# A change to a kernel

A Trainium2 kernel in raw Bass. Each change is traced through the code before it is run; then its result is given, and at the end why.

## The inputs

From the reference program:

~~~python
kernel_name = 'mk_flamingo_gated_d4_seqx_r8_f17b95'
~~~

The reference program's inputs, by name, type and shape:

~~~text
x: float32 [16, 64, 128]
ctx_1024: float32 [16, 64, 128]
mask_BxS_ff1: float32 [16, 64]
mask_BxS2_ik0: int32 [16, 64]
g_xattn: float32 [4]
g_ffn: float32 [4]
L0_ffn_gate_w: float32 [8, 128]
L0_ffn_gate_b: float32 [8]
L0_ffn_w1: float32 [8, 128, 512]
L0_ffn_b1: float32 [8, 512]
L0_ffn_w2: float32 [8, 512, 128]
L0_ffn_b2: float32 [8, 128]
L1_xattn_wq: float32 [128, 128]
L1_xattn_bq: float32 [128]
L1_xattn_wk: float32 [128, 128]
L1_xattn_bk: float32 [128]
L1_xattn_wv: float32 [128, 128]
L1_xattn_bv: float32 [128]
L1_xattn_wo: float32 [128, 128]
L1_xattn_bo: float32 [128]
L1_ffn_Wg: float32 [8, 128]
L1_ffn_W1: float32 [8, 352, 128]
L1_ffn_W2: float32 [8, 128, 352]
L1_ffn_W3: float32 [8, 352, 128]
L2_xattn_Ws: float32 [128, 128]
L2_xattn_W: float32 [128, 128]
L2_xattn_w: float32 [128, 1]
L2_xattn_b: float32 [1, 128]
L2_xattn_Wcw: float32 [1, 128]
L2_xattn_bcw: float32 [1]
L2_xattn_Wcb: float32 [1, 128]
L2_xattn_bcb: float32 [1]
L2_ffn_Wg: float32 [16, 128]
L2_ffn_W1: float32 [16, 128, 128]
L2_ffn_b1: float32 [16, 128]
L2_ffn_W2: float32 [16, 128, 128]
L2_ffn_b2: float32 [16, 128]
L2_ffn_W3: float32 [16, 128, 128]
L2_ffn_b3: float32 [16, 128]
L3_xattn_W_q: float32 [128, 128]
L3_xattn_W_k: float32 [128, 128]
L3_xattn_W_v: float32 [128, 128]
L3_xattn_W_o: float32 [128, 128]
L3_ffn_shared_up: float32 [1, 128, 512]
L3_ffn_shared_down: float32 [1, 512, 128]
L3_ffn_routed_up: float32 [8, 128, 512]
L3_ffn_routed_down: float32 [8, 512, 128]
L3_ffn_router_w: float32 [128, 8]
~~~

## The kernel

This version passes the check below. Parts that the changes do not touch are left out, as marked.

~~~python
import itertools
from contextlib import ExitStack
import numpy as np
import concourse.bass as bass
from concourse import mybir
F32 = mybir.dt.float32
F32R = mybir.dt.float32r
BF16 = mybir.dt.bfloat16
I32 = mybir.dt.int32
ACT = mybir.ActivationFunctionType
ALU = mybir.AluOpType
AX = mybir.AxisListType.X
P = 128
B, S = 16, 64
T = B * S
TILES = T // P
HALF = T // 2
HT = TILES // 2
HEADS, HD = 16, 8
# ... lines 20 to 24 left out
    def __init__(self, layer, experts, hidden, gated, slots, topk, ahead, orders, routed=None):
        self.layer, self.experts, self.gated, self.slots, self.topk, self.ahead = layer, experts, gated, slots, topk, ahead
# ... lines 27 to 50 left out
        at = self.end[self.done(e, t) - 1] + quarters
# ... lines 52 to 58 left out
    def who(self, step, quarters, t=None):
# ... lines 60 to 72 left out
def bcast(ap, dim, count):
    shape = list(ap.shape)
    return ap.unsqueeze(dim).broadcast_to(shape[:dim] + [count] + shape[dim:])
def flamingo(nc, a, out):
    ctx = ExitStack()
    with ctx:
# ... lines 79 to 118 left out
        rope, hmask, rmask, perm = packed["rope"], packed["hmask"], packed["rmask"], packed["perm"]
# ... lines 120 to 129 left out
        mbias = sb("mbias", [P, 2, S])
# ... lines 131 to 134 left out
        gT = sb("gT", [16, T])
# ... lines 136 to 140 left out
        ps = ctx.enter_context(nc.psum_tensor("ps", [P, 8, 512], F32))
        kexp = work[:, 0:4 * T].rearrange("p (b h k) -> p b h k", b=B, h=4)
        q_rows = work[:, 4 * T:6 * T].rearrange("p (r t) -> p r t", r=2)
        s_sub = work[:, 8 * T:10 * T].rearrange("p (r c) -> p r c", r=2)
        p_exp, p_tr = y_g, g_sb
        k_raw = g_sb
        qT, aoT = xc, sq
        SCB = (2, 0)
        DOTS = (6, 5)
# ... lines 150 to 159 stand in the diff
        pairs = work[:, 0:12 * T].rearrange("p (r c) -> p r c", r=6)
        g_all = work[:, 4 * T:12 * T].rearrange("p (e t) -> p e t", e=8)
        g_half = work[:, 4 * T:12 * T].rearrange("p (e t) -> p e t", e=16)
        table = sb("table", [P, 1])
        h_part = [h_act[:, i // 2, (i % 2) * HALF:(i % 2 + 1) * HALF] for i in range(4)]
        h_part += [y_g[:, i // 2, (i % 2) * HALF:(i % 2 + 1) * HALF] for i in range(4)]
        values1 = vblk[0][:].rearrange("p b h c -> p (b h c)")
        h_part += [tile[:, i * HALF:(i + 1) * HALF] for tile, count in ((txt, 2), (kT[0], 2), (values1, 4)) for i in range(count)]
# ... lines 168 to 186 left out
        ln = {k: sem(f"ln_{k}") for k in ("mean", "xc", "sq", "var", "eps", "rstd", "bc", "n", "hi", "lo")}
        pre = {k: sem(f"pre_{k}") for k in ("kv", "scan", "proj", "k", "v", "vcp", "kcp", "txt", "txtcp", "uv", "uvcp", "uv_dram", "uv_in", "wo")}
        at = {k: sem(f"at_{k}") for k in ("q", "qT", "q_rows_lo", "q_rows_hi", "kexp", "sc", "max", "sub", "exp", "tr", "trcp", "pv", "ao", "aot", "aocp", "proj")}
        x2 = {k: sem(f"x2_{k}") for k in ("feat", "fb", "sumA", "sumB", "tanh", "dot", "soft", "exp", "wb", "tw", "d", "bc")}
        once = {k: sem(f"rt_{k}") for k in ("logit", "cur", "e", "w", "gtr", "gT", "rows")}
# ... lines 192 to 199 left out
        def linker(eng, s):
            count = [0]
            def link(ins):
                count[0] += 1
                ins.then_inc(s, 1)
                eng.wait_ge(s, count[0])
            return link
        def half(t):
            return slice(t * HALF, (t + 1) * HALF)
# ... lines 209 to 211 left out
        def nth(m, t=0):
            return m.layer + 1 + (t if m.layer == 2 else m.layer == 3)
# ... lines 214 to 224 left out
        def gates_through(m, e, t):
            return 2 * e + t + 1 if m.gated else e + 1
        def quarter(m, step):
            return m.begin[step] % 4
# ... lines 229 to 234 stand in the diff
        def sum_of(g, features, part=slice(0, 32)):
            b, f = g // 2, (g // 2) % (B // 2) * S + 32 * (g % 2)
            count = part.stop - part.start
            return (pairs[:, g % 6].rearrange("p (f s) -> p f s", s=S)[:, part], bcast(features[:, f + part.start:f + part.stop], 2, S),
                    bcast(txt[:, b * S:(b + 1) * S], 1, count))
# ... lines 240 to 243 left out
        def _(sp):
# ... lines 245 to 248 left out
            def load(m, e):
# ... lines 250 to 253 left out
                dst = w_f32[:, u * m.width:(u + 1) * m.width]
                src = a[f"w{m.layer}"][bass.ds(e, 1)].rearrange("e p w -> (e p) w")
                sp.dma_start(dst, src).then_inc(w_in[m.layer][u], 16)
            def load_up2(g):
                dst = (w_f32 if g < 2 else work)[:, (g % 2) * 8 * P:(g % 2 + 1) * 8 * P].rearrange("p (e w) -> p e w", e=4)
                sp.dma_start(dst, a["w2"][4 * g:4 * g + 4, :, 0:2 * P].rearrange("e p w -> p e w")).then_inc(w2_up_in[g], 16)
            def load_down2(g):
                dst = (w_f32[:, 8 * P:16 * P] if g == 0 else diag[:, :]).rearrange("p (e w) -> p e w", e=8)
                sp.dma_start(dst, a["w2"][8 * g:8 * g + 8, :, 2 * P:3 * P].rearrange("e p w -> p e w")).then_inc(w2_down_in[g], 16)
# ... lines 263 to 271 left out
            for m in MOES:
# ... lines 273 to 310 left out
                sp.wait_ge(once["gT"], nth(m))
                sp.dma_start(g_rows[m.layer], gT[0:m.routed, :]).then_inc(once["rows"], 16)
                sp.wait_ge(once["rows"], 16 * nth(m))
# ... lines 314 to 322 left out
        def _(pe):
            def keep_busy(count, bank):
                for _ in range(count):
                    pe.matmul(ps[:, bank], warm[:, 0:P], warm[:, :], start=True, stop=True)
            def norm_mean(j, t):
                if j:
                    pe.wait_ge(x_done[t], j)
                pe.matmul(ps[:, LNBANK[j, t][0]], cen_w, x[:, half(t)], start=True, stop=True).then_inc(ln["mean"], 1)
            def norm_var(j, t):
                pe.wait_ge(ln["sq"], 2 * j + t + 1)
                for i in range(HT):
                    c = t * HT + i
                    mm = pe.matmul(ps[:, LNBANK[j, t][1], i:i + 1], sq[:, c * P:(c + 1) * P], var_w[:, :], start=True, stop=True)
                mm.then_inc(ln["var"], 1)
            def norm_spread(j, t):
                pe.wait_ge(ln["rstd"], 2 * j + t + 1)
                if LNBANK[j, t][2] == LNBANK[j, t][0]:
                    pe.wait_ge(ln["xc"], 2 * j + t + 1)
                for i in range(HT):
                    c = t * HT + i
                    mm = pe.matmul(ps[:, LNBANK[j, t][2], i * P:(i + 1) * P], rstd[:, c:c + 1].broadcast_to([P, P]), ident, start=True, stop=True)
                mm.then_inc(ln["bc"], 1)
            def logits(m, t):
                E, bank = m.routed, 6 + (t if m.layer == 2 else 0)
                pe.wait_ge(ln["n"], 2 * (2 * m.layer + 1) + t + 1)
                for c in range(t * HT, (t + 1) * HT):
                    mm = pe.matmul(ps[:, bank, c * E:(c + 1) * E], n[:, c * P:(c + 1) * P], wg[m.layer], start=True, stop=True)
                mm.then_inc(once["logit"], 1)
            def norm_rest(j):
# ... lines 352 to 355 left out
                else:
                    keep_busy(2, 7)
                logits(MOES[j // 2], 0)
                norm_var(j, 1)
                pe.wait_ge(ln["xc"], 2 * j + 2)
            def prepare_keys(i, t, r):
                if i == 0 and t == 0:
                    pe.wait_ge(pre["vcp"], r + 1)
                if t == 1 and i == 0:
                    pe.wait_ge(pre["kcp"], r + 1)
                if i == 1:
# ... lines 367 to 373 stand in the diff
                if i == 0 and q >= 2:
                    pe.wait_ge(pre["kcp"], 4)
                    pe.wait_ge(pre["vcp"], q)
# ... lines 377 to 381 left out
                for b in range(4 * q, 4 * q + 4):
                    for h2 in range(2):
                        mm = pe.matmul(ps[h2 * S:(h2 + 1) * S, VBANK[i][q], (b % 4) * P:(b % 4 + 1) * P],
                                       ctxT[:, b * S:(b + 1) * S], w[:, 4], start=True, stop=True)
                mm.then_inc(pre["v"], 1)
# ... lines 387 to 390 left out
            def prepare_weighted():
                pe.wait_ge(x2["fb"], 1)
                for t in range(2):
                    mm = pe.matmul(ps[0:2, t], l2uvpad, ctxT[:, half(t)], start=True, stop=True)
                mm.then_inc(pre["uv"], 1)
            def queries(i, t):
# ... lines 397 to 409 stand in the diff
                for low in range(2):
                    cols = slice(256 * low, 256 * low + 256)
                    for top in range(2):
                        rows = slice(64 * top, 64 * top + 64)
                        for b in range(2):
                            c = p * P + b * S
                            mm = pe.matmul(ps[b * S:(b + 1) * S, SCB[p % 2] + top, cols], q_rows[rows, low, c:c + S],
                                           kexp[rows, 2 * p + b], start=True, stop=True)
                mm.then_inc(at["sc"], 1)
            def attention(i):
                w = (wqk1, wqk3)[i]
                base = PAIRS * i
                def turn(p):
                    g = base + p
                    pe.wait_ge(at["exp"], g + 1)
                    for hp in range(8):
                        if hp % 4 == 0 and g:
                            pe.wait_ge(at["trcp"], 2 * g - 1 + hp // 4)
                        mm = pe.transpose(ps[:, 4 + hp // 4, (hp % 4) * P:(hp % 4 + 1) * P],
                                          p_exp[:, p % 2, hp * P:(hp + 1) * P], ident)
                        if hp % 4 == 3:
                            mm.then_inc(at["tr"], 1)
                def values(p):
# ... lines 433 to 440 stand in the diff
                        for b in range(2):
                            mm = pe.matmul(ps[b * S:(b + 1) * S, 6, hp * 18:(hp + 1) * 18],
                                           p_tr[:, p % 2, hp * P + b * S:hp * P + (b + 1) * S],
                                           vblk[i][:, 2 * p + b, hp], start=True, stop=True)
                    mm.then_inc(at["pv"], 1)
                def turn_out(p):
                    g = base + p
                    pe.wait_ge(at["ao"], g + 1)
                    if g:
                        pe.wait_ge(at["aocp"], g)
                    pe.transpose(ps[:, 7, 0:P], ao[:, p % 2], ident).then_inc(at["aot"], 1)
                def project(t):
                    pe.wait_ge(at["aocp"], base + HT * (t + 1))
                    pe.wait_ge(pre["wo"], i + 1)
                    pe.matmul(ps[:, OBANK[t]], w[:, 5], aoT[:, half(t)], start=True, stop=True).then_inc(at["proj"], 1)
                if i == 0:
                    keep_busy(4, 4)
# ... lines 458 to 461 left out
                    keep_busy(2, 4)
                    norm_spread(2, 1)
                else:
                    scores(1, 0)
                    norm_mean(6, 1)
                    scores(1, 1)
                    norm_var(6, 1)
                    keep_busy(2, 4)
# ... lines 470 to 477 stand in the diff
                        project(0)
                    if p == PAIRS - 1:
                        norm_mean((3, 7)[i], 0)
                    values(p)
                    if p:
                        turn_out(p - 1)
                norm_var((3, 7)[i], 0)
                keep_busy(4, 1)
                turn_out(PAIRS - 1)
                keep_busy(2, 1)
                project(1)
                keep_busy(2, 1)
# ... lines 490 to 494 left out
            def features(t):
                pe.wait_ge(ln["n"], 2 * 4 + t + 1)
                for bank in sorted({FEAT[t], FEAT_COPY[t]}, reverse=True):
                    pe.matmul(ps[:, bank], l2w[:, 1], n[:, half(t)], start=True, stop=True).then_inc(x2["feat"], 1)
            def mask_dots(t):
                pe.wait_ge(in_pack["mask"], 16)
                pe.wait_ge(consts, 2)
                dots = ps[:, DOTS[t]].rearrange("p (f s) -> p f s", s=S)
                pe.matmul(dots, ident, bcast(mbias[:, 1], 1, 8), start=True, stop=False)
            def pair_sums():
                for g in range(2 * B):
# ... lines 506 to 540 left out
                    for q in range(4):
                        mm = pe.matmul(ps[32 * q:32 * q + 32, DOTS[g // B]], l2pad[:, 31 - g:63 - g],
                                       pairs[:, g % 6, q * 512:(q + 1) * 512], start=False, stop=(g % B == B - 1))
                    mm.then_inc(x2["dot"], 1)
            def moe(m, after={}):
                s, L = mo[m.layer], m.layer
                E = m.routed
# ... lines 548 to 550 left out
                def products(dst, e, lo, size, rows, hi, low, first=True, last=True):
                    passes = [(w_hi, hi), (w_hi, low), (w_lo, hi)]
                    for c, (wt, mv) in enumerate(passes):
                        for i in range(len(dst)):
                            mm = pe.matmul(dst[i], wap(wt, e, lo, size, rows), mv[i],
                                           start=(first and c == 0), stop=(last and c == 2))
                    return mm
                def up(step):
# ... lines 559 to 563 left out
                    if not m.gated:
# ... lines 565 to 568 left out
                        mm = products([ps[0:size, q + i] for i in range(len(halves_of(t)))], e, f, size, P,
# ... lines 570 to 575 left out
                    if L == 2:
                        for i in range(2):
                            hi, lo = (w[:, i * P:(i + 1) * P] for w in (up2_hi(e), up2_lo(e)))
                            dst = ps[:, 2 * sl + i]
                            pe.matmul(dst, hi, n_hi[:, half(t)], start=True, stop=False)
                            pe.matmul(dst, hi, n_lo[:, half(t)], start=False, stop=False)
                            mm = pe.matmul(dst, lo, n_hi[:, half(t)], start=False, stop=True)
                        mm.then_inc(s["hid"], 1)
                        return
                    f, size = m.chunks[k]
                    for i in range(2):
                        mm = products([ps[0:size, 2 * sl + i]], e, i * m.hidden + f, size, P, [n_hi[:, half(t)]], [n_lo[:, half(t)]])
                    mm.then_inc(s["hid"], 1)
                def down(step):
# ... lines 590 to 600 left out
                    if step == m.index(e, t)[0]:
                        if e == 1:
                            pe.wait_ge(once["gT"], nth(m))
# ... lines 604 to 613 left out
                def turn_gates(ts=(0, 1)):
                    pe.wait_ge(once["w"], nth(m, ts[0]))
                    w = route_view("w", E)
                    for t in ts:
                        for c in range(HT):
                            mm = pe.transpose(ps[0:E, 6 + t, c * P:(c + 1) * P], w[:, t * HT + c], ident)
                    mm.then_inc(once["gtr"], 1)
                def out_bias(t):
                    pe.wait_ge(once["gT"], nth(m, t))
                    pe.matmul(ps[:, 4 + t], packed["mb2out"][0:E, :], gT[0:E, half(t)], start=True, stop=False)
                def spread_gate(step):
                    e, _, t = m.steps[step]
                    if step == 1:
                        pe.wait_ge(once["e"], nth(m, 1))
                    if step >= 2:
                        pe.wait_ge(s["scaled"], step - 1)
                    pe.matmul(ps[:, 6 + step % 2], ident[0:E, e:e + 1].broadcast_to([E, P]), gT[0:E, half(t)], start=True, stop=True).then_inc(s["sel"], 1)
                if L == 2:
                    for g in pair_sums():
                        if g == 29:
                            pe.wait_ge(ln["lo"], 2 * L + 1)
                            up(0)
                        if g == 30:
# ... lines 637 to 647 stand in the diff
                    up(5)
                    norm_var(5, 1)
                    up(6)
                    up(7)
                    norm_spread(5, 1)
                    up(8)
                    up(9)
                    logits(m, 1)
                    up(10)
                    spread_gate(0)
                    up(11)
                    spread_gate(1)
                    for step in range(12, m.ahead):
                        up(step)
                elif L == 1:
                    pe.wait_ge(ln["lo"], 2 * L + 1)
# ... lines 664 to 668 left out
                    pe.wait_ge(ln["lo"], 2 * L + 2)
                else:
                    pe.wait_ge(ln["lo"], 2 * L + 1)
# ... lines 672 to 680 left out
                    pe.wait_ge(ln["lo"], 2 * L + 2)
                for step in range(m.total):
                    for later in range(m.ahead_of(step - 1), m.ahead_of(step)):
                        up(later)
                    down(step)
                    if L == 2 and step + 2 < SPREAD_BY_PE:
# ... lines 687 to 694 stand in the diff
                        prepare_values(0, 3)
                    if L != 2 and step == 5:
                        if L == 0:
                            pe.wait_ge(pre["vcp"], 4)
# ... lines 699 to 702 left out
            keep_busy(8, 7)
# ... lines 704 to 715 left out
            pe.wait_ge(ln["xc"], 2)
# ... lines 717 to 726 left out
            pe.wait_ge(pre["kcp"], 3)
            logits(MOES[0], 0)
            pe.wait_ge(ln["xc"], 4)
# ... lines 730 to 741 left out
        def _(act):
            def norm_square(j, t):
                act.wait_ge(ln["mean"], 2 * j + t + 1)
                act.activation(sq[:, half(t)], ps[:, LNBANK[j, t][0]], ACT.Square).then_inc(ln["sq"], 1)
            def norm_copy(j, t):
                act.copy(xc[:, half(t)], ps[:, LNBANK[j, t][0]]).then_inc(ln["xc"], 1)
            def norm_high(j, t):
                act.wait_ge(ln["n"], 2 * j + t + 1)
                act.copy(n_hi[:, half(t)], n[:, half(t)]).then_inc(ln["hi"], 1)
# ... lines 751 to 759 left out
            def copy_values(i, q):
# ... lines 761 to 763 left out
                for h2 in range(2):
                    rows = slice(64 * h2, 64 * h2 + 64)
                    src = ps[rows, VBANK[i][q]].rearrange("p (b h c d) -> p (b h) c d", b=4, h=8, c=2)[:, :, h2]
                    dst = vblk[i][rows, 4 * q:4 * q + 4].rearrange("p b h (c d) -> p (b h) c d", c=2)[:, :, h2, 0:8]
                    ins = act.copy(dst, src)
                ins.then_inc(pre["vcp"], 1)
            def copy_keys(i, t, r):
                act.wait_ge(pre["proj"], 4 * i + 2 * t + r + 1)
                dst, src = k_raw[:, r, half(t)], ps[:, KBANK[i][t, r]]
                if i == 0:
                    act.activation(dst, src, ACT.Identity, bias=abias[:, 2 + r:3 + r]).then_inc(pre["kcp"], 1)
                else:
                    act.copy(dst, src).then_inc(pre["kcp"], 1)
# ... lines 777 to 793 left out
            def first_weights(m, piece):
                last = MOES[m.layer - 1]
                if m.layer == 2:
                    act.wait_ge(mo[1]["h_used"], last.done(6))
                    split_hi_up(m, piece)
                    return
                if piece == 0:
# ... lines 801 to 808 stand in the diff
                    low_ready(act, MOES[2], 15, "u")
                src = kT[i][:, half(t)].rearrange("p (b k) -> p b k", k=S)
                ins = act.activation(kexp[:, 8 * t:8 * t + 8, h], src, ACT.Copy, scale=hmask[:, h:h + 1])
                if h == 3:
                    ins.then_inc(at["kexp"], 2)
            def attention(i):
                base = PAIRS * i
                def out_copy(p):
                    act.wait_ge(at["aot"], base + p + 1)
                    if i == 0:
                        ins = act.activation(aoT[:, p * P:(p + 1) * P], ps[:, 7, 0:P], ACT.Identity, bias=abias[:, 6:7])
# ... lines 820 to 822 left out
                if i == 0:
                    query_rows(0, 0)
                norm_square((2, 6)[i], 1)
                norm_copy((2, 6)[i], 1)
                for p in range(PAIRS):
                    act.wait_ge(at["sub"], base + p + 1)
# ... lines 829 to 836 stand in the diff
                        act.wait_ge(at["tr"], 2 * (base + p) + hh + 1)
                        if base + p >= 2:
                            act.wait_ge(at["pv"], base + p - 1)
# ... lines 840 to 851 left out
            def weights_tanh(t):
                act.wait_ge(x2["wb"], t + 1)
                for r in range(2):
                    ins = act.activation(stp[:, 2 + r], stp[:, r], ACT.Tanh, bias=l2b[:, 1 + r:2 + r])
                ins.then_inc(x2["tw"], 1)
            def pair_sums():
# ... lines 858 to 860 left out
                def first_tanh():
                    for part in range(2):
                        act.wait_ge(x2["sumA"], part + 1)
                        dst = pairs[:, 0, 1024 * part:1024 * part + 1024]
# ... lines 865 to 893 left out
            def first_routing():
                E = MOES[2].routed
                act.wait_ge(once["logit"], 2 * 2 + 1)
                act.activation(route_view("e", E)[:, 0:HT], ps[:, 6, 0:HT * E].rearrange("p (c e) -> p c e", e=E),
                               ACT.Exp, scale=-1.0).then_inc(once["e"], 1)
            def moe(m, after={}):
                s, L = mo[m.layer], m.layer
                E = m.routed
                def routing(t=0):
                    if L == 2:
                        act.wait_ge(once["logit"], 2 * m.layer + t + 1)
                        act.activation(route_view("e", E)[:, t * HT:(t + 1) * HT], ps[:, 6 + t, t * HT * E:(t + 1) * HT * E].rearrange("p (c e) -> p c e", e=E),
                                       ACT.Sigmoid).then_inc(once["e"], 1)
                    else:
                        act.wait_ge(once["cur"], (1, 2, 0, 3)[m.layer])
                        act.activation(route_view("e", E), route_view("cur", E), ACT.Tanh, scale=0.5).then_inc(once["e"], 1)
                def hidden(step):
                    e, k, t = m.steps[step]
                    act.wait_ge(s["hid"], step + 1)
                    if not m.gated:
# ... lines 914 to 916 left out
                        src = ps[:, q] if t is not None else ps[:, q:q + 2].rearrange("p a c -> p (a c)")
                        kw = {"bias": moe_bias[0][:, e, k:k + 1]} if L == 0 else {}
                        act.activation(places(h_act, m, step), src, ACT.Gelu, **kw).then_inc(s["act"], 1)
# ... lines 920 to 926 left out
                def high(step):
# ... lines 928 to 937 left out
                    src = h_part[step % 4][0:size]
                    act.copy(h_hi[0:size, (step % 4) // 2, half(step % 2)], src).then_inc(s["hi"], 1)
                def copy_gates(t=0):
                    act.wait_ge(once["gtr"], nth(m, t))
                    if L == 2:
                        act.copy(gT[0:E, half(t)], ps[0:E, 6 + t]).then_inc(once["gT"], 1)
                    else:
                        act.copy(gT[0:E, :], ps[0:E, 6:8].rearrange("p a c -> p (a c)")).then_inc(once["gT"], 1)
# ... lines 946 to 949 left out
                                split(m, e + m.slots)
                if L == 2:
                    copy_gates(0)
# ... lines 953 to 961 stand in the diff
                    for step in range(2, 5):
                        hidden(step)
                        split_hi_up(m, step + 6)
# ... lines 965 to 977 left out
                    for step in range(11, m.total):
                        hidden(step)
                        if step + 3 < 16:
# ... lines 981 to 988 stand in the diff
                                    expand_keys(1, t, 2 * (step - 23 - 5 * t) + h)
                    load_table(ACT.Exp)
                    norm_square(6, 0)
                    norm_copy(6, 0)
                    query_rows(1, 0)
# ... lines 994 to 1054 left out
        def _(dve):
            link = linker(dve, dve_link)
            def norm_eps(j, t):
                dve.wait_ge(ln["var"], 2 * j + t + 1)
                dve.tensor_scalar(var_eps[:, t * HT:(t + 1) * HT], ps[:, LNBANK[j, t][1], 0:HT], EPS, None, ALU.add).then_inc(ln["eps"], 1)
            def norm_out(j, t):
                dve.wait_ge(ln["bc"], 2 * j + t + 1)
                dve.wait_ge(ln["xc"], 2 * j + t + 1)
                dve.tensor_tensor(n[:, half(t)], xc[:, half(t)], ps[:, LNBANK[j, t][2]], ALU.mult).then_inc(ln["n"], 1)
# ... lines 1064 to 1076 stand in the diff
                if part == 0:
                    dve.wait_ge(pre["kcp"], 4 * i + 2 * t + 2)
                    link(dve.tensor_tensor(dst, by_cos, bcast(rope[:, 2], 1, 8), ALU.mult))
                elif part == 1:
                    link(dve.tensor_tensor(by_sin, by_sin, bcast(rope[:, 3], 1, 8), ALU.mult))
# ... lines 1082 to 1091 stand in the diff
                    g = base + p
                    dve.wait_ge(at["sc"], g + 1)
                    sc = ps[:, SCB[p % 2]:SCB[p % 2] + 2].rearrange("p a (h k) -> p (a h) k", k=S)
                    dve.tensor_reduce(mx[:, p % 2], sc, AX, ALU.max).then_inc(at["max"], 1)
# ... lines 1096 to 1098 left out
                    dve.tensor_tensor(s_sub[:, p % 2].rearrange("p (h k) -> p h k", k=S), sc, bcast(mx[:, p % 2], 2, S),
                                      ALU.subtract).then_inc(at["sub"], 1)
                def output(p):
# ... lines 1102 to 1107 left out
                    dve.tensor_tensor(ao[:, p % 2].rearrange("p (h d) -> p h d", d=HD), o[:, :, 0:HD], bcast(rsum[:, p % 2], 2, HD),
                                      ALU.mult).then_inc(at["ao"], 1)
                def update(t):
                    dve.wait_ge(at["proj"], 2 * i + t + 1)
                    bo = abias[:, 5:6] if i == 0 else 0.0
                    dve.scalar_tensor_tensor(x[:, half(t)], ps[:, OBANK[t]], bo, x[:, half(t)], ALU.add, ALU.add).then_inc(x_done[t], 1)
# ... lines 1114 to 1121 left out
                    soft(1)
                    norm_out(6, 1)
                query_rows(i, 1)
                for p in range(PAIRS):
# ... lines 1126 to 1131 stand in the diff
                update(1)
            t3 = h_act[:, 1, 512:1024].rearrange("p (f s) -> p f s", s=S)
            def dots(t):
                return ps[:, DOTS[t]].rearrange("p (f s) -> p f s", s=S)
            def softmax(t):
                dve.wait_ge(x2["dot"], B * (t + 1))
                link(dve.tensor_reduce(st2[:, 0], dots(t), AX, ALU.max))
                dve.tensor_tensor(dots(t), dots(t), bcast(st2[:, 0], 2, S), ALU.subtract).then_inc(x2["soft"], 1)
            def share(t):
# ... lines 1141 to 1149 stand in the diff
            def scale_rows(t):
                dve.wait_ge(x2["tw"], t + 1)
                rows = slice(t * P // 2, (t + 1) * P // 2)
                link(dve.tensor_scalar(stp[:, 0:2], stp[:, 2:4], tg[:, 2:3], None, ALU.mult))
                for r in range(2):
                    dve.tensor_tensor((diag, sq)[r][:, half(t)].rearrange("p (c f) -> p c f", f=8), bcast(perm[:, rows], 2, 8),
                                      bcast(stp[:, r], 1, P // 2), ALU.mult).then_inc(x2["d"], 1)
            def update(t):
                dve.wait_ge(x2["bc"], 2 * t + 1)
                link(dve.tensor_tensor(ps[:, ROWBANK[t][0]], n[:, half(t)], ps[:, ROWBANK[t][0]], ALU.mult))
                link(dve.tensor_tensor(x[:, half(t)], x[:, half(t)], ps[:, ROWBANK[t][0]], ALU.add))
                dve.wait_ge(x2["bc"], 2 * t + 2)
                dve.tensor_tensor(x[:, half(t)], x[:, half(t)], ps[:, ROWBANK[t][1]], ALU.add).then_inc(x_done[t], 1)
            def pair_sums():
# ... lines 1164 to 1169 left out
                def copy_value(q):
                    dve.wait_ge(pre["v"], 4 + q + 1)
                    for h2 in range(2):
                        rows = slice(64 * h2, 64 * h2 + 64)
                        src = ps[rows, VBANK[1][q]].rearrange("p (b h c d) -> p (b h) c d", b=4, h=8, c=2)[:, :, h2]
                        dst = vblk[1][rows, 4 * q:4 * q + 4].rearrange("p b h (c d) -> p (b h) c d", c=2)[:, :, h2, 0:8]
                        ins = dve.tensor_copy(dst, src)
                    ins.then_inc(pre["vcp"], 1)
                def copy_key(r):
                    dve.wait_ge(pre["proj"], 4 + r + 1)
                    dve.tensor_copy(k_raw[:, r, half(0)], ps[:, KBANK[1][0, r]]).then_inc(pre["kcp"], 1)
                for g in range(2 * B):
                    if g == 0:
                        dve.wait_ge(x2["feat"], 1)
                        dve.wait_ge(pre["txtcp"], 1)
                        for part in range(2):
                            dve.tensor_tensor(*sum_of(0, ps[:, FEAT[0]], slice(16 * part, 16 * part + 16)), ALU.add).then_inc(x2["sumA"], 1)
# ... lines 1187 to 1262 left out
                    link(dve.tensor_tensor(same, same, bcast(packed["before"], 1, c1 - c0), ALU.mult))
# ... lines 1264 to 1296 left out
            def finish(m, e, t):
                s, L = mo[m.layer], m.layer
                yy, xh = ps[:, acc_bank(m, e) + t], x[:, half(t)]
                dst = yy if L == 1 and t == 1 else y_g[:, e % 2, half(t)]
# ... lines 1301 to 1317 left out
            def moe(m, after={}, between={}):
                s, L = mo[m.layer], m.layer
                E = m.routed
# ... lines 1321 to 1328 left out
                def scale(step):
                    h = h_part[step % parts]
                    dve.wait_ge(s["mul"], step + 1)
                    if step < SPREAD_BY_PE:
                        dve.wait_ge(s["sel"], step + 1)
                        dve.tensor_tensor(h, h, ps[:, 6 + step % 2], ALU.mult).then_inc(s["scaled"], 1)
# ... lines 1335 to 1337 left out
                    dve.tensor_tensor(h, h, g_half[:, e], ALU.mult).then_inc(s["scaled"], 1)
                def low(step):
                    dve.wait_ge(s["hi"], step + 1)
                    if m.gated:
                        size = m.chunks[m.steps[step][1]][1]
                        hi, lo = (h[0:size, (step % 4) // 2, half(step % 2)] for h in (h_hi, h_lo))
                        src = h_part[step % parts][0:size]
                    else:
                        hi, lo, src = (places(h, m, step) for h in (h_hi, h_lo, h_act))
                    dve.tensor_tensor(lo, src, hi.bitcast(F32), ALU.subtract).then_inc(s["lo"], 1)
                def gate(e, t=None):
                    acc, toks = acc_bank(m, e), slice(0, T) if t is None else half(t)
                    yy = ps[:, acc:acc + 2].rearrange("p a c -> p (a c)") if t is None else ps[:, acc + t]
                    dst, g = y_g[:, e % 2, toks], g_all[:, e % 8, toks]
                    dve.wait_ge(s["h_used"], m.done(e, t))
                    dve.wait_ge(g_in[e % 8], g_loads(m, e))
                    if L == 0:
                        dve.scalar_tensor_tensor(dst, yy, moe_bias[0][:, e, 4:5], g, ALU.add, ALU.mult).then_inc(s["gate"], 1)
                    else:
                        dve.tensor_tensor(dst, yy, g, ALU.mult).then_inc(s["gate"], 1)
                def accumulate(e):
# ... lines 1359 to 1363 left out
                    dve.tensor_tensor(x[:, :], x[:, :], y_g[:, e % 2], ALU.add).then_inc(s["acc"], 1)
                def differences():
                    lg = ps[:, 6, 0:TILES * E].rearrange("p (c e) -> p c e", e=E)
                    dve.wait_ge(once["logit"], 2 * (m.layer + 1))
# ... lines 1368 to 1371 left out
                    dve.tensor_tensor(route_view("cur", E), lg, bcast(rt_m[:, 3, 0:TILES], 2, E), ALU.subtract).then_inc(once["cur"], 1)
                    dve.wait_ge(once["cur"], (1, 2, 0, 3)[L])
# ... lines 1374 to 1378 left out
                if L == 2:
                    steps = itertools.count()
                    def ahead():
                        product(next(steps))
                    def add(t):
                        dve.wait_ge(s["h_used"], m.last_of(t))
                        dve.tensor_tensor(x[:, half(t)], ps[:, 4 + t], x[:, half(t)], ALU.add).then_inc(x_done[t], 1)
                    norm_out(5, 0)
                    norm_low(5, 0)
                    for part in (route, weigh_chosen):
                        part(m, tiles=(0, HT))
# ... lines 1390 to 1397 stand in the diff
                    update(1)
                    ahead()
                    ahead()
                    norm_eps(5, 1)
                    ahead()
                    ahead()
                    norm_out(5, 1)
                    ahead()
                    norm_low(5, 1)
                    ahead()
                    ahead()
                    rest = lambda: None
                    second = iter([ahead, rest, lambda: (ahead(), scale(0)), ahead, lambda: scale(1), rest, rest, rest])
                    for part in (route, weigh_chosen):
                        part(m, lambda: next(second)(), (HT, TILES))
                    for step in range(2, m.total):
                        if step + 12 < m.total:
                            ahead()
                        scale(step)
# ... lines 1417 to 1589 left out
def constants():
# ... lines 1591 to 1597 left out
    scale = 1.0 / np.sqrt(HD)
# ... lines 1599 to 1601 left out
    c["before"] = np.tile(np.tril(np.ones((4, 4), np.float32), -1).reshape(1, 16), (P, 1))
# ... lines 1603 to 1660 left out
~~~

## The check

Each version is built for the chip and then run in the instruction-level simulator with its race detector on. The run must end, and the outputs must be finite and agree with the reference within bounds. A version can fail by a data race, a semaphore race, a deadlock, NaN or inf, wrong values, a read of memory that it has not written, or a refusal by the build. The simulator fills memory that was never written with NaN and refuses most reads of bytes that still belong to an earlier tile. The race detector takes semaphore waits and drains, with what follows from them, as order. Queue order serves between TensorE's matmuls and transposes, except in the row-tile case below; on another engine it does not order a compute instruction's write after an earlier compute instruction's read, whatever the distance. It also counts as data races, when nothing orders them, two engines on one PSUM bank and 32-partition quadrant, reads included; two matmuls from different row tiles of one tiling mode into one bank and quadrant; and two Pool instructions in which different Q7 cores both read or both write the same 16 partitions, the cores being counted from each operand's start partition. A wait on an engine's compute instruction covers its earlier compute instructions. Most reads of SBUF or PSUM bytes last written under another tensor's name are refused, padding included.

## Change 1, to the kernel above

~~~diff
--- before.py
+++ after.py
@@ -150,10 +150,10 @@
         FEAT = (2, 3)
         FEAT_COPY = (0, 3)
         stp = ps[:, 7, 0:32].rearrange("p (r f) -> p r f", r=4)
-        KBANK = ({(t, r): 6 + r for t in range(2) for r in range(2)}, {(0, 0): 4, (0, 1): 4, (1, 0): 6, (1, 1): 6})
+        KBANK = ({(t, r): 6 + r for t in range(2) for r in range(2)}, {(0, 0): 4, (0, 1): 4, (1, 0): 4, (1, 1): 7})
         VBANK = ((6, 7, 7, 7), (0, 1, 0, 1))
         ROWBANK = ((0, 1), (5, 7))
-        QBANK, OBANK = (0, 6), (3, 7)
+        OBANK = (3, 7)
         LNBANK = {(j, t): (t, 2 + t, 4 + t) for j in range(8) for t in range(2)}
         LNBANK.update({(j, t): (4 + t, 6 + t, 4 + t) for j in (2, 4) for t in range(2)})
         LNBANK.update({(5, 1): (5, 7, 5), (2, 1): (6, 7, 6), (6, 0): (6, 7, 6), (6, 1): (6, 7, 6)})
@@ -229,6 +229,12 @@
         def places(tile, m, step):
             q = quarter(m, step)
             return tile[:, q // 2] if m.steps[step][2] is None else tile[:, q // 2, half(q % 2)]
+        def queries_of(t):
+            return half(0) if t == 0 else slice(HALF + (t - 1) * HALF // 2, HALF + t * HALF // 2)
+        def query_bank(t, r):
+            return ps[:, r] if t == 0 else ps[:, 6 + r, HALF // 2:]
+        def query_part(p):
+            return 0 if p < HT else p // 2 - 1
         def halves_of(t):
             return range(2) if t is None else [t]
         POOL_SUMS = [g for g in range(2, 2 * B) if g % 2 == 0]
@@ -367,7 +373,7 @@
                     if t == 0 and r == 0:
                         pe.wait_ge(pre["txtcp"], 2)
                     else:
-                        pe.wait_ge(pre["kcp"], 4 + 2 * t + r)
+                        pe.wait_ge(pre["kcp"], 4 + (r if t == 0 else 2))
                 pe.matmul(ps[:, KBANK[i][t, r]], (wqk1, wqk3)[i][:, 2 + r], ctxT[:, half(t)], start=True, stop=True).then_inc(pre["proj"], 1)
             def prepare_values(i, q):
                 w = (wqk1, wqk3)[i]
@@ -397,13 +403,16 @@
                 w = (wqk1, wqk3)[i]
                 if t == 0:
                     pe.wait_ge(mo[2 * i]["mul" if i else "act"], MOES[2 * i].total)
-                pe.wait_ge(ln["n"], 2 * (2, 6)[i] + t + 1)
-                pe.matmul(ps[:, QBANK[t]], w[:, 0], n[:, half(t)], start=True, stop=True)
-                pe.matmul(ps[:, QBANK[t] + 1], w[:, 1], n[:, half(t)], start=True, stop=True).then_inc(at["q"], 1)
+                pe.wait_ge(ln["n"], 2 * (2, 6)[i] + min(t, 1) + 1)
+                if t == 2:
+                    pe.wait_ge(at["qT"], 3 * i + 2)
+                for r in range(2):
+                    mm = pe.matmul(query_bank(t, r), w[:, r], n[:, queries_of(t)], start=True, stop=True)
+                mm.then_inc(at["q"], 1)
             def scores(i, p):
                 g = PAIRS * i + p
-                pe.wait_ge(at["q_rows_lo"], 2 * i + p // HT + 1)
-                pe.wait_ge(at["q_rows_hi"], 2 * i + p // HT + 1)
+                pe.wait_ge(at["q_rows_lo"], 3 * i + query_part(p) + 1)
+                pe.wait_ge(at["q_rows_hi"], 3 * i + query_part(p) + 1)
                 if p >= 2:
                     pe.wait_ge(at["sub"], g - 1)
                 pe.wait_ge(at["kexp"], g // 2 + 1)
@@ -433,8 +442,6 @@
                     g = base + p
                     if g:
                         pe.wait_ge(at["ao"], g)
-                    if p == 0:
-                        pe.wait_ge(at["qT"], 2 * i + 2)
                     for hp in range(8):
                         if hp % 4 == 0:
                             pe.wait_ge(at["trcp"], 2 * g + 1 + hp // 4)
@@ -470,8 +477,8 @@
                     norm_spread(6, 1)
                 for p in range(PAIRS):
                     turn(p)
-                    if p == 0:
-                        queries(i, 1)
+                    if p in (0, 2):
+                        queries(i, 1 + p // 2)
                     if p + 2 < PAIRS:
                         scores(i, p + 2)
                     if p == PAIRS - 2:
@@ -637,11 +644,15 @@
                             pe.wait_ge(x2["sumA"], own_sums(2 * B - 1))
                             up(1)
                     turn_gates((0,))
-                    keep_busy(14, 4)
+                    prepare_keys(1, 1, 0)
+                    prepare_keys(1, 1, 1)
+                    keep_busy(6, 3)
                     up(2)
+                    pe.wait_ge(pre["kcp"], 7)
                     out_bias(0)
                     up(3)
                     weights_out(1, 0)
+                    pe.wait_ge(pre["kcp"], 8)
                     weights_out(1, 1)
                     up(4)
                     norm_mean(5, 1)
@@ -687,8 +698,6 @@
                         spread_gate(step + 2)
                     if L == 2 and step == SPREAD_BY_PE:
                         turn_gates((1,))
-                    if L == 2 and step in (5, 8):
-                        prepare_keys(1, 1, (step - 5) // 3)
                     if L == 2 and step == SPREAD_BY_PE + 4:
                         out_bias(1)
                     if L == 0 and step == 0:
@@ -801,8 +810,8 @@
                     act.wait_ge(mo[m.layer - 1]["h_used"], last.total)
                 (split_hi_up, split_hi_down)[piece % 2](m, piece // 2)
             def query_rows(i, t):
-                act.wait_ge(at["qT"], 2 * i + t + 1)
-                act.activation(q_rows[:, 1, half(t)], qT[:, half(t)], ACT.Copy, scale=rmask[:, 1:2]).then_inc(at["q_rows_hi"], 1)
+                act.wait_ge(at["qT"], 3 * i + t + 1)
+                act.activation(q_rows[:, 1, queries_of(t)], qT[:, queries_of(t)], ACT.Copy, scale=rmask[:, 1:2]).then_inc(at["q_rows_hi"], 1)
             def expand_keys(i, t, h):
                 act.wait_ge(pre["k"], 2 * i + t + 1)
                 if i == 1:
@@ -829,8 +838,8 @@
                     if base + p >= 2:
                         act.wait_ge(at["tr"], 2 * (base + p) - 2)
                     act.activation(p_exp[:, p % 2], s_sub[:, p % 2], ACT.Exp).then_inc(at["exp"], 1)
-                    if p == 1:
-                        query_rows(i, 1)
+                    if p in (1, 3):
+                        query_rows(i, 1 + p // 2)
                     if p >= 2:
                         out_copy(p - 2)
                     for hh in range(2):
@@ -953,9 +962,11 @@
                     softmax_exp(1)
                     load_table(ACT.Silu)
                     hidden(0)
+                    copy_keys(1, 1, 0)
                     for e in range(4, 6):
                         split_hi_up(m, e)
                     hidden(1)
+                    copy_keys(1, 1, 1)
                     weights_tanh(1)
                     for e in range(6, 8):
                         split_hi_up(m, e)
@@ -981,8 +992,6 @@
                             split_hi_up(m, step + 3)
                         if step == 18:
                             copy_gates(1)
-                        if step in (19, 22):
-                            copy_keys(1, 1, (step - 19) // 3)
                         for t in range(2):
                             if step - 23 - 5 * t in (0, 1):
                                 for h in range(2):
@@ -1064,13 +1073,14 @@
             def norm_low(j, t):
                 dve.wait_ge(ln["hi"], 2 * (j // 2) + t + 1)
                 dve.tensor_tensor(n_lo[:, half(t)], n[:, half(t)], n_hi[:, half(t)].bitcast(F32), ALU.subtract).then_inc(ln["lo"], 1)
-            def rotate(dst, t, banks, tab, bias):
-                v = dst[:, half(t)].rearrange("p (b s) -> p b s", s=S)
-                tmp = ps[:, banks + 1].rearrange("p (b s) -> p b s", s=S)
+            def rotate(dst, t, tab, bias):
+                count = (queries_of(t).stop - queries_of(t).start) // S
+                v = dst[:, queries_of(t)].rearrange("p (b s) -> p b s", s=S)
+                src, tmp = (query_bank(t, r).rearrange("p (b s) -> p b s", s=S) for r in range(2))
                 b0 = abias[:, bias:bias + 1] if bias is not None else 0.0
                 b1 = abias[:, bias + 1:bias + 2] if bias is not None else 0.0
-                dve.scalar_tensor_tensor(v, ps[:, banks].rearrange("p (b s) -> p b s", s=S), b0, bcast(rope[:, tab], 1, 8), ALU.add, ALU.mult)
-                link(dve.scalar_tensor_tensor(tmp, tmp, b1, bcast(rope[:, tab + 1], 1, 8), ALU.add, ALU.mult))
+                dve.scalar_tensor_tensor(v, src, b0, bcast(rope[:, tab], 1, count), ALU.add, ALU.mult)
+                link(dve.scalar_tensor_tensor(tmp, tmp, b1, bcast(rope[:, tab + 1], 1, count), ALU.add, ALU.mult))
                 return dve.tensor_tensor(v, v, tmp, ALU.add)
             def turn_keys(i, t, part):
                 dst, by_cos, by_sin = (v[:, half(t)].rearrange("p (b s) -> p b s", s=S) for v in (kT[i], k_raw[:, 0], k_raw[:, 1]))
@@ -1082,10 +1092,10 @@
                 else:
                     dve.tensor_tensor(dst, dst, by_sin, ALU.add).then_inc(pre["k"], 1)
             def query_rows(i, t):
-                dve.wait_ge(at["q"], 2 * i + t + 1)
-                rotate(qT, t, QBANK[t], 0, 0 if i == 0 else None).then_inc(at["qT"], 1)
-                dve.wait_ge(at["qT"], 2 * i + t + 1)
-                dve.tensor_scalar(q_rows[:, 0, half(t)], qT[:, half(t)], rmask[:, 0:1], None, ALU.mult).then_inc(at["q_rows_lo"], 1)
+                dve.wait_ge(at["q"], 3 * i + t + 1)
+                rotate(qT, t, 0, 0 if i == 0 else None).then_inc(at["qT"], 1)
+                dve.wait_ge(at["qT"], 3 * i + t + 1)
+                dve.tensor_scalar(q_rows[:, 0, queries_of(t)], qT[:, queries_of(t)], rmask[:, 0:1], None, ALU.mult).then_inc(at["q_rows_lo"], 1)
             def attention(i):
                 base = PAIRS * i
                 def soft(p):
@@ -1126,6 +1136,8 @@
                     if p + 2 < PAIRS:
                         soft(p + 2)
                     output(p)
+                    if p == 1:
+                        query_rows(i, 2)
                     if p == PAIRS - 2:
                         update(0)
                 norm_eps((3, 7)[i], 0)
@@ -1141,9 +1153,11 @@
                 dve.wait_ge(x2["exp"], t + 1)
                 link(dve.tensor_reduce(st2[:, 0], dots(t), AX, ALU.add))
                 link(dve.reciprocal(st2[:, 1], st2[:, 0]))
-            def weigh(t):
+            def weigh(t, between=lambda: None):
                 dve.wait_ge(pre["uv_in"], 128)
                 for r in range(2):
+                    if r == 1:
+                        between()
                     link(dve.tensor_tensor(t3, dots(t), bcast(uv[:, r], 1, 8), ALU.mult))
                     link(dve.tensor_reduce(stp[:, r], t3, AX, ALU.add))
                 dve.tensor_tensor(stp[:, 0:2], stp[:, 0:2], bcast(st2[:, 1], 1, 2), ALU.mult).then_inc(x2["wb"], 1)
@@ -1390,8 +1404,7 @@
                     softmax(1)
                     share(1)
                     ahead()
-                    weigh(1)
-                    ahead()
+                    weigh(1, ahead)
                     scale_rows(1)
                     ahead()
                     ahead()
~~~

### Trace

1. The diff, in order.
 - KBANK[1]: (1,0) moves to bank 4 and (1,1) to bank 7. QBANK goes.
 - New helpers: `queries_of` (t=0 is half 0, t=1 columns 512:768, t=2 columns 768:1024), `query_bank` (t=0 banks 0/1; otherwise banks 6/7, columns 256:512), `query_part`.
 - `prepare_keys`: for t=1 both r wait kcp 6.
 - `queries`: three parts, with `at["q"]`, `at["qT"]` and `at["q_rows_*"]` counted 3 per block; t=2 waits qT 3i+2.
 - `values`: the wait for qT at p==0 is removed.
 - PE `attention`: queries(i,1) at p=0, queries(i,2) at p=2.
 - PE `moe` L==2: both t=1 key matmuls come after `turn_gates((0,))`, keep_busy uses bank 3, and waits kcp 7 and 8 are added. The old calls at steps 5 and 8 go.
 - ACT: query_rows at p=1 and 3; copy_keys(1,1,0) after hidden(0) and copy_keys(1,1,1) after hidden(1); the old ones go.
 - DVE: rotate works over the parts; query_rows(i,2) follows output(1); `weigh(1, ahead)` puts product(1) between r=0 and r=1.

2. Shapes of the query parts. T=1024, HALF=512, HT=4, and each pair covers 128 columns. t=1 is 512:768, pairs 4 and 5; t=2 is 768:1024, pairs 6 and 7. `query_part`: p=4,5 give 1, p=6,7 give 2, so scores wait for q_rows 3i+2 and 3i+3. In rotate, count is 8, 4, 4, and 256 columns split into 4×64. `ps[:, 6 + r, HALF // 2:]` is 256 fp32, inside one bank. The shapes agree.

3. Counts of the query parts. In block 0, q runs 1,2,3; block 1 waits 4,5,6. ACT query_rows(i,1) is at p=1 and query_rows(i,2) at p=3, waiting qT 3i+3. DVE does part 2 after output(1), which needs PE values(1), and PE then issues queries(2) in trip 2. PE queries(2) waits qT 3i+2, which DVE raises before its loop. ACT at p=3 waits on DVE output(1), which does not depend on ACT's third trip. No cycle shows here.

4. Is PE `values(0)` ordered after DVE's rotate of t=1? `values` writes `ps[b * S:(b + 1) * S, 6, hp * 18:(hp + 1) * 18]`, which is bank 6, columns 0:144, on all four quadrants. `rotate` for t=1 reads `query_bank(1, 0)`, bank 6, columns 256:512, on all partitions. The columns are disjoint, but the Trainium skill's PSUM page says that two engines in one bank and 32-partition quadrant collide even at disjoint columns. An order is therefore required.

5. Walk of block 0, p=0. PE runs turn(0) (exp 1), queries(0,1) (incrementing q to 2), scores(0,2), values(0).
 - scores(0,2) waits q_rows 1, sub 1 and kexp. DVE raises sub 1 in soft(0), ahead of `query_rows(i, 1)`.
 - values(0), with g=0, now waits only `at["trcp"]` 1 and 2.
 - ACT's p=0 trip waits sub 1 and tr 1, 2. Its `query_rows(i, 1 + p // 2)` starts at p=1, so its p=0 work does not wait for qT 2. The end of the trcp copy is in lines left out, but even a DVE copy for p=0 would have to stand after rotate to give order. The printed DVE loop after query_rows holds soft, output, query_rows and update; no copy of p_tr is printed there.
 The removed line `pe.wait_ge(at["qT"], 2 * i + 2)` was the one that ordered this pair. DVE may still be reading bank 6 when the value matmuls write it. Nothing printed closes this.

6. The second query part at p=2. PE finished values(1) and turn_out(0) in trip 1, so it holds ao ≥ 1. In trip 2 it issues turn(2), then queries(0,2), writing banks 6 and 7, with ln, qT 2 as its waits. DVE `output(1)` reads the value sums of bank 6 (its source lines are left out, but `values` writes there) and raises ao 2. PE waits ao 2 first in values(2), after queries(0,2). turn(2) waits exp 3 and trcp, and exp 3 needs sub 3, which comes from `soft(p + 2)` in DVE's trip 0, before output(1). So the query matmul in bank 6 and DVE's read in output(1) are unordered as well. Bank 7 has the like pair: ACT out_copy(0) reads columns 0:128, in ACT's trip 2 after exp 3, and queries(0,2) does not wait aocp 1.

7. Now bank 4 for the keys. (1,0) follows the t=0 keys; kcp 6 covers DVE's copy_key(1), so those keys are read out. out_bias(0) writes bank 4 after kcp 7. That is closed by `pe.wait_ge(pre["kcp"], 7)`.

8. Bank 7 for key (1,1). `stp = ps[:, 7, 0:32]` lies in it. The first half's scale_rows and tanh come before norm_out(5,0) and thus before once["w"], which turn_gates waits on, so the old contents are done with. The second half: DVE runs softmax(1), share(1), product(0), then `weigh(1, ahead)`, whose r=0 pass writes `stp[:, 0]` by tensor_reduce before `between()`. Does DVE wait for kcp 8? No printed DVE line does. share waits exp 2, which ACT raises before hidden(0). product's own waits are left out; by its role it consumes hidden(0), which precedes copy_keys(1,1,1) on ACT, and up(0) precedes the key matmul on PE. Only PE waits kcp 8, before weights_out(1,1). So the key matmul and ACT's read of all of bank 7 have no printed order against DVE's stp write. This could also overwrite 8 key columns.

9. keep_busy(6, 3) writes bank 3. up(0) used banks 0/1 and up(1) banks 2/3, if `sl` counts by steps; DVE's product(1) or ACT could be reading bank 3 then. The `sl` lines are left out, so this is not decided.

10. Weighing. The pair in step 5 comes first: PE matmuls in bank 6 against DVE's rotate in attention block 0, with the ordering wait deleted and no replacement. Steps 6 and 8 add further unordered PSUM pairs. Values might still be right in block 0, since columns are disjoint, but the race detector counts bank and quadrant. The forecast is a data race, a PSUM bank conflict.

Verdict before the run: it fails with a data race (chance of passing: 4 in 100).

### Result

The version failed with a data race.

~~~text
PsumBankConflict: PSUM bank conflict (core 0): DVE READ(ps) and the earlier PE WRITE(ps) both use PSUM bank 6, partitions 0-31, and nothing orders them: the earlier instruction is PE instruction #543 and engine DVE is only synchronized with PE instructions through #532.
Prior Instruction I-931 :  PE Matmult out=[dt.float32@ps_set+3090:[[4096, 64], [1, 18]]] in=[dt.float32@vblk1_set+18:[[2304, 128], [1, 18]], dt.float32@g_sb_set+128:[[2048, 128], [1, 64]]] start_tensor_calc=True stop_tensor_calc=True tile_size=(128, 64) tile_position=(0, 0) 
Current Instruction I-5272 : DVE TensorScalarPtr wait:S[at_q]>=2 out=[dt.float32@xc_set+512:[[1024, 128], [1, 256]]] in=[dt.float32@ps_set+3328:[[4096, 128], [1, 256]], dt.float32@p_attn1_set+262:[[1093, 128], [1, 1]], dt.float32@p_attn1_set:[[1093, 128], [0, 4], [1, 64]]] op0=AluOpType.add reverse0=False op1=AluOpType.mult reverse1=False apply_transpose=False is_tensor_scalar_addr=False is_scalar_tensor_tensor=True is_tensor_tensor_scan=False negate_second_output=False 
~~~

## Trying a fix

Step 5 found this: I-931 is `values(0)` at 3072 + 18, I-5272 is `rotate` at 3072 + 256. `values` needs `qT` waits at pairs 0 and 2; steps 6 and 8 need `ao`, `aocp` and `kcp` waits. Step 9's bank 3 likely holds `up(1)`.

~~~diff
--- before.py
+++ after.py
@@ -407,4 +407,6 @@
                 if t == 2:
                     pe.wait_ge(at["qT"], 3 * i + 2)
+                    pe.wait_ge(at["ao"], PAIRS * i + 2)
+                    pe.wait_ge(at["aocp"], PAIRS * i + 1)
                 for r in range(2):
                     mm = pe.matmul(query_bank(t, r), w[:, r], n[:, queries_of(t)], start=True, stop=True)
@@ -443,4 +445,6 @@
                     if g:
                         pe.wait_ge(at["ao"], g)
+                    if p in (0, 2):
+                        pe.wait_ge(at["qT"], 3 * i + 2 + p // 2)
                     for hp in range(8):
                         if hp % 4 == 0:
@@ -645,7 +649,7 @@
                             up(1)
                     turn_gates((0,))
+                    keep_busy(6, 4)
                     prepare_keys(1, 1, 0)
                     prepare_keys(1, 1, 1)
-                    keep_busy(6, 3)
                     up(2)
                     pe.wait_ge(pre["kcp"], 7)
@@ -1160,4 +1164,6 @@
                         between()
                     link(dve.tensor_tensor(t3, dots(t), bcast(uv[:, r], 1, 8), ALU.mult))
+                    if t == 1 and r == 0:
+                        dve.wait_ge(pre["kcp"], 8)
                     link(dve.tensor_reduce(stp[:, r], t3, AX, ALU.add))
                 dve.tensor_tensor(stp[:, 0:2], stp[:, 0:2], bcast(st2[:, 1], 1, 2), ALU.mult).then_inc(x2["wb"], 1)
~~~

The `qT` waits put both rotations before the value matmuls; `ao` and `aocp` free banks 6 and 7 before the third query part. `kcp` 8 precedes the `stp` write, and the busy matmuls use bank 4 before the keys claim it. No printed wait closes a cycle: `output(1)` and `out_copy(0)` need only PE work of trip 1. Left-out waits in `hidden` or `split_hi_up`, and other uses of `g_sb`, remain the risk. Chance of passing: 77 in 100.

The patched version passed the check.

The failing run's message names step 5's pair. The patch restores the wait for `qT` 2 at pair 0, which orders that pair, and adds the like at pair 2 against the rotation of the third query part, a pair that the trace does not mention. No part of the patch was tested alone; the bank 4 move rests on left-out `up` lines. Given up are, among others, the overlaps of the value matmuls of pairs 0 and 2 with the rotations, and of the last queries with `output(1)` and `out_copy(0)`. The patched version was not run on a chip.

## Why change 1 failed

The rule comes from the check and the PSUM page: two engines in one bank and 32-partition quadrant need an order, even at disjoint columns. Before the change, the wait for `qT` at pair 0 gave it: the value matmuls stood behind the rotation, although those queries lay in bank 6 then too. On a chip, accesses that overlap in time would raise `PSUM_COLLISION`, status 1004, and give the reader wrong data.

The trace in hindsight. The forecast before the run was right, and step 5 decided it. Step 8 is false in "No printed DVE line does" and "Only PE waits kcp 8": `turn_keys` has `dve.wait_ge(pre["kcp"], 4 * i + 2 * t + 2)`, which is 8 for i=1, t=1, though its call site is not printed. The doubts of steps 6 and 8 were not run alone; the patched version closes both with waits. Step 9 stays undecided, and the patched version moves `keep_busy` to bank 4, ahead of the keys.

To carry over. When a change deletes a semaphore wait or moves a PSUM access, list every PSUM bank that the accesses concerned read or write, and find what orders each against the accesses of the other engines (TensorE, ScalarE, VectorE) in the same bank and quadrant, reads included, even at disjoint columns.
